# Splitting part of the first FFN's down projection into fp16 high and low halves, and moving the second FFN's first token transposes and low parts earlier

A Trainium2 kernel in raw Bass, reviewed for correctness before it was run.

## The reference

~~~python
import numpy as np
import jax
import jax.numpy as jnp
def _softmax(x, axis=-1):
    return jax.nn.softmax(x, axis=axis)
def _gelu(x):
    return jax.nn.gelu(x, approximate=True)
def _silu(x):
    return jax.nn.silu(x)
def _sigmoid(x):
    return jax.nn.sigmoid(x)
def _layernorm(x, axis=-1, eps=1e-05):
    m = jnp.mean(x, axis=axis, keepdims=True)
    v = jnp.var(x, axis=axis, keepdims=True)
    return (x - m) / jnp.sqrt(v + eps)
def _scatter_add(tgt, idx, src, axis=0):
    return tgt.at[idx].add(src)
def _segment_sum(src, seg, n):
    return jax.ops.segment_sum(src, seg, n)
kernel_name = 'mk_macaron_d1_jaxref_r8_368061'
def setup_inputs(seed: int=0):
    np.random.seed(seed)
    _w = jnp.asarray
    def _L0_attn_setup():
        import jax, jax.numpy as jnp
        import numpy as np
        B, T, D = (8, 512, 128)
        def log_g(x):
            return jnp.where(x >= 0, jnp.log(jnp.maximum(x, 0) + 0.5), -jax.nn.softplus(-x))
        key = jax.random.key(seed)
        kx, kf, ki, kh = jax.random.split(key, 4)
        s = 1.0 / np.sqrt(D).astype(np.float32)
        return {'x': jax.random.normal(kx, (B, T, D), dtype=jnp.float32), 'Wf': jax.random.normal(kf, (D, D), dtype=jnp.float32) * s, 'Wi': jax.random.normal(ki, (D, D), dtype=jnp.float32) * s, 'Wh': jax.random.normal(kh, (D, D), dtype=jnp.float32) * s}
    _L0_attn_in = _L0_attn_setup()
    def _L0_ffn_setup():
        import jax, jax.numpy as jnp
        import numpy as np
        EPS = 1e-08
        def _ternary_linear(x, w):
            alpha = jnp.mean(jnp.abs(w))
            w_t = jnp.sign(w) * (jnp.abs(w) > 0.5 * alpha).astype(w.dtype)
            w_q = w + jax.lax.stop_gradient(w_t - w)
            d = x.shape[-1]
            rms = jnp.sqrt(jnp.sum(x * x, axis=-1, keepdims=True)) / jnp.sqrt(jnp.asarray(d, x.dtype))
            x_norm = x / (rms + EPS)
            return jnp.einsum('bsd,fd->bsf', x_norm, w_q)
        key = jax.random.key(seed)
        k1, k2, k3 = jax.random.split(key, 3)
        d_model, d_ff = (128, 512)
        B, S = (4, 512)
        x = jax.random.normal(k1, (B, S, d_model), dtype=jnp.float32)
        w_up = jax.random.normal(k2, (d_ff, d_model), dtype=jnp.float32) * 0.02
        w_down = jax.random.normal(k3, (d_model, d_ff), dtype=jnp.float32) * 0.02
        return {'x': x, 'w_up': w_up, 'w_down': w_down}
    _L0_ffn_in = _L0_ffn_setup()
    _d = {'L0_attn_x': _L0_attn_in['x'], 'L0_attn_Wf': _L0_attn_in['Wf'], 'L0_attn_Wi': _L0_attn_in['Wi'], 'L0_attn_Wh': _L0_attn_in['Wh'], 'L0_ffn_w_up': _L0_ffn_in['w_up'], 'L0_ffn_w_down': _L0_ffn_in['w_down']}
    _x0 = _d['L0_attn_x']
    _d['L0_attn_x'] = jax.random.normal(jax.random.fold_in(jax.random.key(seed), 1), (32, 256, 128), dtype=_x0.dtype)
    del _x0
    return _d
def reference(L0_attn_x, L0_attn_Wf, L0_attn_Wi, L0_attn_Wh, L0_ffn_w_up, L0_ffn_w_down):
    def _L0_attn_ref(x, Wf, Wi, Wh):
        import jax, jax.numpy as jnp
        import numpy as np
        B, T, D = (8, 512, 128)
        def log_g(x):
            return jnp.where(x >= 0, jnp.log(jnp.maximum(x, 0) + 0.5), -jax.nn.softplus(-x))
        log_f = jax.nn.log_sigmoid(jnp.einsum('btd,ed->bte', x, Wf))
        log_i = jax.nn.log_sigmoid(jnp.einsum('btd,ed->bte', x, Wi))
        log_tilde_h = log_g(jnp.einsum('btd,ed->bte', x, Wh))
        b, t, d = x.shape
        log_h0 = jnp.full((b, 1, d), jnp.log(jnp.float32(0.5)), dtype=x.dtype)
        log_values = jnp.concatenate([log_h0, log_i + log_tilde_h], axis=1)
        a_star = jnp.concatenate([jnp.zeros((b, 1, d), x.dtype), jnp.cumsum(log_f, axis=1)], axis=1)
        log_h0_plus_b_star = jax.lax.associative_scan(jnp.logaddexp, log_values - a_star, axis=1)
        log_h = a_star + log_h0_plus_b_star
        return jnp.exp(log_h)[:, 1:]
    def _L0_ffn_ref(x, w_up, w_down):
        import jax, jax.numpy as jnp
        import numpy as np
        EPS = 1e-08
        def _ternary_linear(x, w):
            alpha = jnp.mean(jnp.abs(w))
            w_t = jnp.sign(w) * (jnp.abs(w) > 0.5 * alpha).astype(w.dtype)
            w_q = w + jax.lax.stop_gradient(w_t - w)
            d = x.shape[-1]
            rms = jnp.sqrt(jnp.sum(x * x, axis=-1, keepdims=True)) / jnp.sqrt(jnp.asarray(d, x.dtype))
            x_norm = x / (rms + EPS)
            return jnp.einsum('bsd,fd->bsf', x_norm, w_q)
        h = jax.nn.gelu(_ternary_linear(x, w_up), approximate=False)
        return _ternary_linear(h, w_down)
    x = L0_attn_x
    x = x + 0.5 * _L0_ffn_ref(_layernorm(x, axis=-1), L0_ffn_w_up, L0_ffn_w_down)
    x = x + _L0_attn_ref(_layernorm(x, axis=-1), L0_attn_Wf, L0_attn_Wi, L0_attn_Wh)
    x = x + 0.5 * _L0_ffn_ref(_layernorm(x, axis=-1), L0_ffn_w_up, L0_ffn_w_down)
    return x
_drawn_inputs = setup_inputs
def setup_inputs(seed=0):
    import zlib
    import numpy as np
    out = dict(_drawn_inputs(seed))
    spreads = {}
    factors = {}
    for name, (base, spread) in spreads.items():
        noise = np.random.default_rng([zlib.crc32(name.encode()), seed]).standard_normal(out[name].shape)
        drawn = base * np.exp(spread * noise) if base else spread * noise
        out[name] = jnp.asarray(drawn.astype(out[name].dtype))
    for name, factor in factors.items():
        out[name] = (out[name] * factor).astype(out[name].dtype)
    return out
~~~

## The kernel before

This version passed the check below.

~~~python
from contextlib import ExitStack
import concourse.bass as bass
from concourse import mybir
F32 = mybir.dt.float32
F16 = mybir.dt.float16
ALU = mybir.AluOpType
ACT = mybir.ActivationFunctionType
AXIS = mybir.AxisListType
P = 128
TILES = 4
GT = TILES * P
LN_EPS = 1e-5
RMS_EPS = 1e-8
H_SPLIT = 256.0
SPLIT = 4096.0
def build_macaron(nc, x_in, w_f, w_i, w_h, w_up, w_down, x_out):
    batch, seq, d = x_in.shape
    dff = w_up.shape[0]
    chunks = dff // P
    groups = batch * seq // GT
    assert d == P and chunks == 4 and GT % seq == 0 and groups % 2 == 0
    x_src = x_in.rearrange("b s d -> (b s) d").rearrange("(n p) d -> p n d", p=P)
    x_dst = x_out.rearrange("b s d -> (b s) d").rearrange("(n p) d -> p n d", p=P)
    with ExitStack() as ctx:
        def sb(name, shape, dt=F32):
            return ctx.enter_context(nc.sbuf_tensor(name, shape, dt))
        def sem(name):
            return ctx.enter_context(nc.semaphore(name))
        X = sb("X", [P, groups * TILES, d])
        ident = sb("ident", [P, P])
        ones = sb("ones", [P, P])
        up_raw = sb("up_raw", [P, chunks, d])
        down_raw = sb("down_raw", [P, dff])
        gate_raw = sb("gate_raw", [P, 3, d])
        below = sb("below", [P, dff])
        up_t = sb("up_t", [P, dff])
        down_t = sb("down_t", [P, dff])
        abs_sum = sb("abs_sum", [P, 2])
        limit = sb("limit", [P, 4])
        up_w = sb("up_w", [P, dff], F16)
        down_w = sb("down_w", [P, chunks, d])
        gate_w = sb("gate_w", [P, 3, d])
        eps_tile = sb("eps_tile", [P, 3, TILES])
        half_tile = sb("half_tile", [P, 8])
        st = [sb(f"st{l}", [P, 2, TILES, 6]) for l in range(3)]
        mv_now = [sb(f"mv_now{l}", [P, 2, TILES, 2]) for l in range(3)]
        rstd = [sb(f"rstd{l}", [P, groups * TILES]) for l in range(3)]
        shift = [sb(f"shift{l}", [P, groups * TILES]) for l in range(3)]
        var_eps = [sb(f"var_eps{l}", [P, 2, 8]) for l in range(3)]
        var_root = [sb(f"var_root{l}", [P, 2, 8]) for l in range(3)]
        ln_den = sb("ln_den", [P, 2, TILES])
        xn = sb("xn", [P, 2, TILES, d])
        xt_hi = sb("xt_hi", [P, 2, GT], F16)
        xt_lo = sb("xt_lo", [P, 2, GT], F16)
        h = sb("h", [P, 2, chunks, GT])
        h_hi = sb("h_hi", [P, 2, 2, GT], F16)
        h_lo = sb("h_lo", [P, 2, 2, GT], F16)
        down_w16 = sb("down_w16", [P, 2, d], F16)
        down_w256 = sb("down_w256", [P, 2, d])
        h_sq = sb("h_sq", [P, chunks, GT])
        h_sq2 = sb("h_sq2", [P, 2, GT])
        q = sb("q", [P, 2, GT])
        ms = sb("ms", [P, 2, TILES])
        rms = sb("rms", [P, 2, TILES])
        rms_den = sb("rms_den", [P, 2, TILES])
        y_scale = sb("y_scale", [P, 2, TILES])
        xt = sb("xt", [P, 2, GT])
        sig = sb("sig", [P, 2, 3, GT])
        cand = sb("cand", [P, 2, GT])
        inject = sb("inject", [P, 2, GT])
        hidden = sb("hidden", [P, 2, GT])
        banks = [ctx.enter_context(nc.psum_tensor(f"bank{n}", [P, GT], F32)) for n in range(2)]
        U01 = ctx.enter_context(nc.psum_tensor("U01", [P, 2, GT], F32))
        U23 = ctx.enter_context(nc.psum_tensor("U23", [P, 2, GT], F32))
        Y = ctx.enter_context(nc.psum_tensor("Y", [P, 2, TILES, d], F32))
        T, S = banks
        U = [U01, U23]
        Z = [[U01[:, 0, :], U01[:, 1, :], U23[:, 0, :]],
             [U23[:, 1, :], Y[:, 0].rearrange("p t d -> p (t d)"), Y[:, 1].rearrange("p t d -> p (t d)")]]
        O = S
        x_loaded = [sem("x_loaded_even"), sem("x_loaded_odd")]
        x_stored = [sem("x_stored_even"), sem("x_stored_odd")]
        w_up_loaded, w_down_loaded, w_gate_loaded = sem("w_up_loaded"), sem("w_down_loaded"), sem("w_gate_loaded")
        consts_set, ident_zero = sem("consts_set"), sem("ident_zero")
        wsum_done, wtotal_done, limit_done = sem("wsum_done"), sem("wtotal_done"), sem("limit_done")
        below_done, ternary_done = sem("below_done"), sem("ternary_done")
        w_turned, w_taken, w_scaled = sem("w_turned"), sem("up_w_taken"), sem("w_scaled")
        other_w_taken = sem("other_w_taken")
        h_hi_done, h_lo_done = sem("h_hi_done"), sem("h_lo_done")
        mv_done = [sem(f"mv_done{l}") for l in range(3)]
        var_set = [sem(f"var_set{l}") for l in range(3)]
        root_done = [sem(f"root_done{l}") for l in range(3)]
        rstd_done = [sem(f"rstd_done{l}") for l in range(3)]
        shift_done = [sem(f"shift_done{l}") for l in range(3)]
        den_done, rms_den_done = sem("den_done"), sem("rms_den_done")
        xn_ready, xt_ready, xt_taken = sem("xn_ready"), sem("xt_ready"), sem("xt_taken")
        hi_ready, up_ready, gelu_done, sq_done = sem("hi_ready"), sem("up_ready"), sem("gelu_done"), sem("sq_done")
        sq2_done, q_ready = sem("sq2_done"), sem("q_ready")
        ssq_ready, ms_taken, rms_ready, y_scale_done = sem("ssq_ready"), sem("ms_taken"), sem("rms_ready"), sem("y_scale_done")
        down_done, ffn_added = sem("down_done"), sem("ffn_added")
        gate_ready, sig_done, cand_done = sem("gate_ready"), sem("sig_done"), sem("cand_done")
        inject_done, scan_done, turned_back, rnn_added = sem("inject_done"), sem("scan_done"), sem("turned_back"), sem("rnn_added")
        block = ctx.enter_context(nc.Block())
        def span(eng, start, stop, loop_from, loop_to, step):
            assert loop_from % 2 == 0 and loop_to % 2 == 0
            for k in range(start, loop_from):
                step(k, k % 2, lambda g: 0 <= g < groups)
            with eng.Fori(loop_from // 2, loop_to // 2) as pair:
                for j in range(2):
                    step(pair * 2 + j, j, lambda g: True)
            for k in range(loop_to, stop):
                step(k, k % 2, lambda g: 0 <= g < groups)
        def wait_alone(eng, *waits):
            if not all(isinstance(value, int) for _, value in waits):
                waits = [(semaphore, eng.snap(value)) for semaphore, value in waits]
                eng.wait_ge(consts_set, 3)
            for semaphore, value in waits:
                eng.wait_ge(semaphore, value)
        def tile_cols(g, n=TILES, t=0):
            return bass.ds(g * TILES + t, n)
        @block.sync
        def _(sp):
            def load(g, par):
                sp.dma_start(X[:, tile_cols(g), :], x_src[:, tile_cols(g), :]).then_inc(x_loaded[par], 16)
            load(0, 0)
            load(1, 1)
            with sp.Fori(1, groups // 2) as pair:
                for j in range(2):
                    sp.wait_ge(x_loaded[j], pair * 16)
                    load(pair * 2 + j, j)
            with sp.Fori(0, groups // 2) as pair:
                for j in range(2):
                    sp.wait_ge(ffn_added, pair * 2 + (groups + 1 + j))
                    g = pair * 2 + j
                    sp.dma_start(x_dst[:, tile_cols(g), :], X[:, tile_cols(g), :]).then_inc(x_stored[j], 16)
            for j in range(2):
                sp.wait_ge(x_stored[j], 16 * (groups // 2))
        @block.gpsimd
        def _(pool):
            nc.gpsimd.memset(ident[:], 0.0).then_inc(ident_zero, 1)
            nc.gpsimd.memset(ones[:], 1.0).then_inc(consts_set, 1)
            nc.gpsimd.memset(half_tile[:], 0.5).then_inc(consts_set, 1)
            for n, value in enumerate((LN_EPS, LN_EPS * SPLIT ** -2, SPLIT ** -2)):
                nc.gpsimd.memset(eps_tile[:, n, :], value).then_inc(consts_set, 1)
            pool.wait_ge(ident_zero, 1)
            nc.gpsimd.affine_select(out=ident[:], in_=ident[:], compare_op=ALU.not_equal, fill=1.0, base=0,
                                    pattern=[[-1, P]], channel_multiplier=1).then_inc(consts_set, 1)
            pool.wait_ge(consts_set, 6)
            def ln_roots(l, g, par):
                pool.wait_ge(mv_done[l], g + 1)
                var = mv_now[l][:, par, :, 1]
                if l == 1:
                    nc.gpsimd.tensor_tensor(var_eps[l][:, par, 0:4], var, eps_tile[:, 0, :], ALU.add).then_inc(var_set[l], 1)
                else:
                    nc.gpsimd.tensor_tensor(var_eps[l][:, par, 4:8], var, eps_tile[:, 2, :], ALU.mult).then_inc(var_set[l], 1)
                    pool.wait_ge(var_set[l], g * 2 + 1)
                    nc.gpsimd.tensor_tensor(var_eps[l][:, par, 0:4], var_eps[l][:, par, 4:8], eps_tile[:, 1, :],
                                            ALU.add).then_inc(var_set[l], 1)
                per = 1 if l == 1 else 2
                pool.wait_ge(var_set[l], g * per + per)
                nc.gpsimd.tensor_tensor(var_root[l][:, par, 0:4 * per], var_eps[l][:, par, 0:4 * per],
                                        half_tile[:, 0:4 * per], ALU.pow).then_inc(root_done[l], 1)
            def rms_root(F, par):
                pool.wait_ge(ms_taken, F + 1)
                nc.gpsimd.tensor_tensor(rms[:, par, :], ms[:, par, :], half_tile[:, 0:TILES],
                                        ALU.pow).then_inc(rms_ready, 1)
            def add_squares(F, par):
                pool.wait_ge(sq2_done, F * 2 + 2)
                if not isinstance(F, int) or F >= 2:
                    pool.wait_ge(ssq_ready, F - 1)
                nc.gpsimd.tensor_tensor(q[:, par, :], h_sq2[:, 0, :], h_sq2[:, 1, :], ALU.add).then_inc(q_ready, 1)
            def ffn1(k, par, on):
                if on(k - 2):
                    ln_roots(1, k - 2, par)
                if on(k - 1):
                    rms_root(k - 1, 1 - par)
                if on(k):
                    add_squares(k, par)
                if on(k + 4):
                    ln_roots(0, k + 4, par)
            def rnn(k, par, on):
                if on(k):
                    pool.wait_ge(cand_done, k + 1)
                    pool.wait_ge(sig_done, k * 3 + 2)
                    nc.gpsimd.tensor_tensor(inject[:, par, :], sig[:, par, 1, :], cand[:, par, :],
                                            ALU.mult).then_inc(inject_done, 1)
                if on(k - 3):
                    ln_roots(2, k - 3, 1 - par)
            def ffn2(k, par, on):
                if on(k - 1):
                    rms_root(k - 1 + groups, 1 - par)
                if on(k):
                    add_squares(k + groups, par)
            span(pool, -4, groups + 2, 2, groups - 4, ffn1)
            span(pool, 0, groups + 3, 4, groups, rnn)
            span(pool, 0, groups + 1, 2, groups, ffn2)
        @block.scalar
        def _(act):
            nc.scalar.dma_start(up_raw[:], w_up.rearrange("(c p) d -> p c d", p=P)).then_inc(w_up_loaded, 16)
            nc.scalar.dma_start(down_raw[:], w_down).then_inc(w_down_loaded, 16)
            for n, w in enumerate((w_h, w_i, w_f)):
                nc.scalar.dma_start(gate_raw[:, n, :], w).then_inc(w_gate_loaded, 16)
            act.preload_act_table(ACT.Gelu)
            def norm(l, g, par):
                older = [(xt_ready, g + l * groups - 1)] if l or not isinstance(g, int) or g >= 2 else []
                wait_alone(act, (shift_done[l], g + 1), *older)
                for t in range(TILES):
                    m = nc.scalar.activation(xn[:, par, t, :], X[:, tile_cols(g, 1, t), :].rearrange("p a d -> p (a d)"),
                                             ACT.Identity, bias=shift[l][:, tile_cols(g, 1, t)],
                                             scale=rstd[l][:, tile_cols(g, 1, t)])
                m.then_inc(xn_ready, 1)
            def high_part(second, g, par):
                act.wait_ge(xt_ready, g + (2 * groups if second else 0) + 1)
                if second or not isinstance(g, int) or g >= 2:
                    act.wait_ge(up_ready, (g + (groups if second else 0)) * 2 - 2)
                nc.scalar.copy(xt_hi[:, par, :], T[:]).then_inc(hi_ready, 1)
            def ffn(second):
                off = groups if second else 0
                def gelu(g, par, half):
                    F = g + off
                    act.wait_ge(up_ready, F * 2 + half + 1)
                    if half == 0 and (second or not isinstance(g, int) or g >= 2):
                        act.wait_ge(down_done, F - 1)
                    nc.scalar.activation(h[:, par, 2 * half:2 * half + 2, :], U[half][:], ACT.Gelu,
                                         scale=1.0 / SPLIT).then_inc(gelu_done, 1)
                def square(g, par, half):
                    F = g + off
                    act.wait_ge(gelu_done, F * 2 + half + 1)
                    if second or not isinstance(g, int) or g >= 1:
                        act.wait_ge(sq2_done, F * 2 + half - 1)
                    nc.scalar.activation(h_sq[:, 2 * half:2 * half + 2, :], h[:, par, 2 * half:2 * half + 2, :],
                                         ACT.Square).then_inc(sq_done, 1)
                def high_half(g, par):
                    act.wait_ge(gelu_done, (g + off) * 2 + 1)
                    nc.scalar.mul(h_hi[:, par], h[:, par, 0:2, :], H_SPLIT).then_inc(h_hi_done, 1)
                def step(k, par, on):
                    if not second and isinstance(k, int) and k == -1:
                        norm(0, 0, 0)
                        act.wait_ge(w_turned, 1)
                        nc.scalar.copy(up_w[:], Y[:, 0].rearrange("p t d -> p (t d)")).then_inc(w_taken, 1)
                    if on(k):
                        gelu(k, par, 0)
                        if second or (isinstance(k, int) and k == 0):
                            gelu(k, par, 1)
                        else:
                            square(k, par, 0)
                            gelu(k, par, 1)
                    if isinstance(k, int) and k == -1:
                        if not second:
                            high_part(second, 0, 0)
                    elif on(k + 1) and not (second and isinstance(k, int) and k == 0):
                        high_part(second, k + 1, 1 - par)
                    elif on(k) and not second and not (isinstance(k, int) and k == 0):
                        copy_turned(0, 0)
                    if on(k):
                        if second:
                            high_half(k, par)
                        if second or (isinstance(k, int) and k == 0):
                            square(k, par, 0)
                        square(k, par, 1)
                    if on(k + 2) and not second:
                        norm(0, k + 2, par)
                    elif on(k) and not second:
                        norm(1, k + 2 - groups, par)
                    if second and isinstance(k, int) and k == -1:
                        high_part(second, 1, 1)
                span(act, -1, groups, 2, groups - 2, step)
            def copy_turned(g, par):
                act.wait_ge(xt_ready, g + groups + 1)
                if not isinstance(g, int) or g >= 2:
                    act.wait_ge(gate_ready, g * 3 - 3)
                nc.scalar.copy(xt[:, par, :], T[:]).then_inc(xt_taken, 1)
            def rnn(k, par, on):
                if on(k):
                    act.wait_ge(gate_ready, k * 3 + 1)
                    if not isinstance(k, int) or k >= 2:
                        act.wait_ge(scan_done, k * 2 - 2)
                    nc.scalar.activation(sig[:, par, 0, :], Z[par][0], ACT.Sigmoid).then_inc(sig_done, 1)
                if on(k + 1) and not (isinstance(k, int) and k < 0):
                    copy_turned(k + 1, 1 - par)
                elif isinstance(k, int) and k == groups - 1:
                    high_part(True, 0, 0)
                if on(k):
                    for n in (1, 2):
                        act.wait_ge(gate_ready, k * 3 + n + 1)
                        nc.scalar.activation(sig[:, par, n, :], Z[par][n], ACT.Sigmoid).then_inc(sig_done, 1)
                if on(k + 3):
                    norm(1, k + 3, 1 - par)
                elif isinstance(k, int) and k < groups - 3 + 3:
                    norm(2, k + 3 - groups, 1 - par)
            ffn(False)
            act.preload_act_table(ACT.Sigmoid)
            span(act, -1, groups, 2, groups - 4, rnn)
            act.preload_act_table(ACT.Gelu)
            act.wait_ge(other_w_taken, 2)
            nc.scalar.copy(down_w16[:], down_w[:, 0:2, :]).then_inc(w_scaled, 1)
            nc.scalar.mul(down_w256[:], down_w[:, 2:4, :], H_SPLIT).then_inc(w_scaled, 1)
            ffn(True)
        @block.tensor
        def _(pe):
            pe.wait_ge(consts_set, 6)
            pe.wait_ge(wsum_done, 2)
            pe.matmul(S[:, 0:2], ones[:], abs_sum[:], start=True, stop=True).then_inc(wtotal_done, 1)
            pe.wait_ge(ternary_done, 1)
            for c in range(chunks):
                t = pe.transpose(Y[:, 0, c, :], up_t[:, c * P:(c + 1) * P], ident[:])
            t.then_inc(w_turned, 1)
            def turn_gate_weights():
                pe.wait_ge(w_gate_loaded, 48)
                pe.wait_ge(limit_done, 1)
                for n in range(3):
                    t = pe.transpose(S[:, n * P:(n + 1) * P], gate_raw[:, n, :], ident[:])
                t.then_inc(w_turned, 1)
            def turn_down_weights():
                pe.wait_ge(ternary_done, 2)
                for c in range(chunks):
                    t = pe.transpose(Y[:, 1, c, :], down_t[:, c * P:(c + 1) * P], ident[:])
                t.then_inc(w_turned, 1)
            def turn(g, par, base):
                pe.wait_ge(xn_ready, g + base + 1)
                if base or not isinstance(g, int) or g >= 1:
                    pe.wait_ge(xt_taken, g + base)
                for t in range(TILES):
                    m = pe.transpose(T[:, t * P:(t + 1) * P], xn[:, par, t, :], ident[:])
                m.then_inc(xt_ready, 1)
            def up(g, par, second):
                F = g + (groups if second else 0)
                pe.wait_ge(xt_taken, g + (2 * groups if second else 0) + 1)
                if not second and isinstance(g, int) and g == 0:
                    pe.wait_ge(w_taken, 1)
                for half in range(2):
                    if second or not isinstance(g, int) or g >= 1:
                        pe.wait_ge(gelu_done, F * 2 + half - 1)
                    if second and isinstance(g, int) and g == 0:
                        pe.wait_ge(sig_done, 3 * groups - 4 + 2 * half)
                        pe.wait_ge(cand_done, groups - 1 + half)
                    for c in range(2):
                        f0 = (2 * half + c) * P
                        pe.matmul(U[half][:, c, :], up_w[:, f0:f0 + P], xt_hi[:, par, :], start=True, stop=False)
                        m = pe.matmul(U[half][:, c, :], up_w[:, f0:f0 + P], xt_lo[:, par, :], start=False, stop=True)
                    m.then_inc(up_ready, 1)
            def sum_features(g, par, second):
                if not second and isinstance(g, int) and g == 0:
                    pe.wait_ge(other_w_taken, 2)
                F = g + (groups if second else 0)
                pe.wait_ge(q_ready, F + 1)
                if second or not isinstance(g, int) or g >= 1:
                    pe.wait_ge(ms_taken, F)
                for t in range(TILES):
                    m = pe.matmul(S[:, t:t + 1], q[:, par, t * P:(t + 1) * P], ones[:, 0:1], start=True, stop=True)
                m.then_inc(ssq_ready, 1)
            def down(g, par, second):
                F = g + (groups if second else 0)
                if second or not isinstance(g, int) or g >= 2:
                    pe.wait_ge(ffn_added, F - 1)
                if second:
                    pe.wait_ge(h_lo_done, g + 1)
                for t in range(TILES):
                    cols = slice(t * P, (t + 1) * P)
                    if second:
                        products = [(half[:, par, c, cols], down_w16[:, c, :]) for c in range(2) for half in (h_hi, h_lo)]
                        products += [(h[:, par, c, cols], down_w256[:, c - 2, :]) for c in range(2, chunks)]
                    else:
                        products = [(h[:, par, c, cols], down_w[:, c, :]) for c in range(chunks)]
                    for n, (tokens, weights) in enumerate(products):
                        m = pe.matmul(Y[:, par, t, :], tokens, weights, start=(n == 0), stop=(n == len(products) - 1))
                m.then_inc(down_done, 1)
            def ffn(second):
                base = 2 * groups if second else 0
                def step(k, par, on):
                    if on(k) and not (second and isinstance(k, int) and k == 0):
                        up(k, par, second)
                    if on(k + 1) and not (second and isinstance(k, int) and k == 0):
                        turn(k + 1, 1 - par, base)
                    elif on(k) and not second:
                        turn(0, 0, groups)
                    if not second and isinstance(k, int) and k == -1:
                        turn_gate_weights()
                    if not second and isinstance(k, int) and k == 0:
                        turn_down_weights()
                    if on(k - 1):
                        if not second and isinstance(k, int) and k == groups:
                            gates(0, 0)
                            turn(1, 1, groups)
                        if second and isinstance(k, int) and k == 1:
                            pe.wait_ge(rnn_added, groups)
                            pe.wait_ge(w_scaled, 2)
                        if not second:
                            sum_features(k - 1, 1 - par, second)
                        down(k - 1, 1 - par, second)
                        if second:
                            sum_features(k - 1, 1 - par, second)
                span(pe, 0 if second else -1, groups + 1, 2, groups - 2, step)
            def gates(g, par):
                pe.wait_ge(xt_taken, g + groups + 1)
                if isinstance(g, int) and g == 0:
                    pe.wait_ge(gelu_done, 2 * groups)
                if not isinstance(g, int) or g >= 2:
                    pe.wait_ge(sig_done, g * 3 - 3)
                    pe.wait_ge(cand_done, g - 1)
                for n in range(3):
                    if isinstance(g, int) and g == 1 and n:
                        pe.wait_ge(ffn_added, groups - 2 + n)
                    pe.matmul(Z[par][n], gate_w[:, n, :], xt[:, par, :], start=True, stop=True).then_inc(gate_ready, 1)
            def rnn(k, par, on):
                if on(k + 1) and not (isinstance(k, int) and k == 0):
                    turn(k + 1, 1 - par, groups)
                elif isinstance(k, int) and k == groups - 1:
                    turn(0, 0, 2 * groups)
                if on(k) and not (isinstance(k, int) and k == 0):
                    gates(k, par)
                if isinstance(k, int) and k == groups:
                    up(0, 0, True)
                if on(k - 2):
                    pe.wait_ge(scan_done, k * 2 - 2)
                    if isinstance(k, int) and k == 2:
                        pe.wait_ge(ms_taken, groups)
                    else:
                        pe.wait_ge(rnn_added, k - 2)
                    for t in range(TILES):
                        m = pe.transpose(O[:, t * P:(t + 1) * P], hidden[:, par, t * P:(t + 1) * P], ident[:])
                    m.then_inc(turned_back, 1)
                if isinstance(k, int) and k == groups:
                    turn(1, 1, 2 * groups)
            ffn(False)
            span(pe, 0, groups + 2, 4, groups - 2, rnn)
            ffn(True)
        @block.vector
        def _(dve):
            vec = nc.vector
            def weight_sum(n):
                dve.wait_ge((w_up_loaded, w_down_loaded)[n], 16)
                vec.tensor_reduce(abs_sum[:, n:n + 1], down_raw[:] if n else up_raw[:].rearrange("p c d -> p (c d)"),
                                  AXIS.X, ALU.add, apply_absolute_value=True).then_inc(wsum_done, 1)
            def weight_limits():
                dve.wait_ge(wtotal_done, 1)
                for n in range(2):
                    for sign in range(2):
                        m = vec.tensor_scalar(limit[:, 2 * n + sign:2 * n + sign + 1], S[:, n:n + 1],
                                              (0.5 if sign == 0 else -0.5) / (dff * d), None, ALU.mult)
                m.then_inc(limit_done, 1)
                dve.wait_ge(limit_done, 1)
            def ternary(n, raw, out):
                if n:
                    dve.wait_ge(ternary_done, n)
                vec.tensor_scalar(below[:], raw, limit[:, 2 * n + 1:2 * n + 2], None, ALU.is_lt).then_inc(below_done, 1)
                dve.wait_ge(below_done, n + 1)
                vec.scalar_tensor_tensor(out=out[:], in0=raw, scalar=limit[:, 2 * n:2 * n + 1], in1=below[:],
                                         op0=ALU.is_gt, op1=ALU.subtract).then_inc(ternary_done, 1)
            def take_gate_weights():
                dve.wait_ge(w_turned, 2)
                vec.tensor_copy(gate_w[:], S[:, 0:3 * d].rearrange("p (g d) -> p g d", d=d)).then_inc(other_w_taken, 1)
            def take_down_weights():
                dve.wait_ge(w_turned, 3)
                vec.tensor_copy(down_w[:], Y[:, 1]).then_inc(other_w_taken, 1)
            def bn(l, g, par, x_written, count):
                wait_alone(dve, (x_written, count))
                for t in range(TILES):
                    vec.bn_stats(st[l][:, par, t, :], X[:, tile_cols(g, 1, t), :])
            def mean_var(l, par):
                for t in range(TILES):
                    m = vec.bn_aggr(mv_now[l][:, par, t, :], st[l][:, par, t, :])
                m.then_inc(mv_done[l], 1)
            def ln_den_step(l, g, par):
                dve.wait_ge(root_done[l], g + 1)
                if l != 1:
                    vec.scalar_tensor_tensor(out=ln_den[:, par, :], in0=var_root[l][:, par, 0:4], scalar=RMS_EPS,
                                             in1=var_root[l][:, par, 4:8], op0=ALU.mult, op1=ALU.add).then_inc(den_done, 1)
            def ln_rstd_step(l, g, par, den_count):
                if l != 1:
                    dve.wait_ge(den_done, den_count)
                vec.reciprocal(rstd[l][:, tile_cols(g)],
                               var_root[l][:, par, 0:4] if l == 1 else ln_den[:, par, :]).then_inc(rstd_done[l], 1)
            def ln_shift_step(l, g, par):
                dve.wait_ge(rstd_done[l], g + 1)
                vec.scalar_tensor_tensor(out=shift[l][:, tile_cols(g)], in0=mv_now[l][:, par, :, 0], scalar=-1.0,
                                         in1=rstd[l][:, tile_cols(g)], op0=ALU.mult, op1=ALU.mult).then_inc(shift_done[l], 1)
            def norm(l, g, par):
                dve.wait_ge(shift_done[l], g + 1)
                dve.wait_ge(xt_ready, g + l * groups - 1)
                for t in range(TILES):
                    m = vec.tensor_scalar(xn[:, par, t, :], X[:, tile_cols(g, 1, t), :].rearrange("p a d -> p (a d)"),
                                          rstd[l][:, tile_cols(g, 1, t)], shift[l][:, tile_cols(g, 1, t)],
                                          ALU.mult, ALU.add)
                m.then_inc(xn_ready, 1)
            def low_part(g, par, l):
                dve.wait_ge(hi_ready, g + (groups if l else 0) + 1)
                vec.tensor_tensor(xt_lo[:, par, :], T[:], xt_hi[:, par, :], ALU.subtract).then_inc(xt_taken, 1)
            def low_half(g, par):
                dve.wait_ge(h_hi_done, g + 1)
                vec.scalar_tensor_tensor(out=h_lo[:, par], in0=h[:, par, 0:2, :], scalar=H_SPLIT, in1=h_hi[:, par],
                                         op0=ALU.mult, op1=ALU.subtract).then_inc(h_lo_done, 1)
            def sum_squares(F, half):
                dve.wait_ge(sq_done, F * 2 + half + 1)
                if not isinstance(F, int) or F >= 1:
                    dve.wait_ge(q_ready, F)
                vec.tensor_tensor(h_sq2[:, half, :], h_sq[:, 2 * half, :], h_sq[:, 2 * half + 1, :],
                                  ALU.add).then_inc(sq2_done, 1)
            def mean_square(F, par):
                dve.wait_ge(ssq_ready, F + 1)
                vec.tensor_scalar(ms[:, par, :], S[:, 0:TILES], 1.0 / dff, None, ALU.mult).then_inc(ms_taken, 1)
            def y_den_step(F, par, times=2.0):
                dve.wait_ge(rms_ready, F + 1)
                vec.tensor_scalar(rms_den[:, par, :], rms[:, par, :], RMS_EPS, times, ALU.add, ALU.mult).then_inc(rms_den_done, 1)
            def y_scale_step(F, par):
                dve.wait_ge(rms_den_done, F + 1)
                vec.reciprocal(y_scale[:, par, :], rms_den[:, par, :]).then_inc(y_scale_done, 1)
            def y_add_step(F, g, par):
                dve.wait_ge(y_scale_done, F + 1)
                dve.wait_ge(down_done, F + 1)
                for t in range(TILES):
                    xt_ = X[:, tile_cols(g, 1, t), :].rearrange("p a d -> p (a d)")
                    m = vec.scalar_tensor_tensor(out=xt_, in0=Y[:, par, t, :], scalar=y_scale[:, par, t:t + 1], in1=xt_,
                                                 op0=ALU.mult, op1=ALU.add)
                m.then_inc(ffn_added, 1)
            def candidate(g, par):
                dve.wait_ge(sig_done, g * 3 + 1)
                if not isinstance(g, int) or g >= 2:
                    dve.wait_ge(inject_done, g - 1)
                vec.scalar_tensor_tensor(out=cand[:, par, :], in0=Z[par][0], scalar=0.5, in1=sig[:, par, 0, :],
                                         op0=ALU.add, op1=ALU.max).then_inc(cand_done, 1)
            def ffn1(k, par, on):
                if isinstance(k, int) and k == groups + 1:
                    candidate(0, 0)
                if on(k - 2):
                    y_den_step(k - 2, par)
                if on(k + 2):
                    ln_den_step(0, k + 2, par)
                if on(k - 2):
                    y_scale_step(k - 2, par)
                if on(k + 2):
                    ln_rstd_step(0, k + 2, par, k + 3)
                if on(k - 2):
                    y_add_step(k - 2, k - 2, par)
                if on(k + 2):
                    ln_shift_step(0, k + 2, par)
                if on(k - 2):
                    bn(1, k - 2, par, ffn_added, k - 1)
                if on(k + 4):
                    bn(0, k + 4, par, x_loaded[par], (k + 4) * 8 + (8 if par else 16))
                dve.drain()
                if on(k - 2):
                    mean_var(1, par)
                if on(k + 4):
                    mean_var(0, par)
                if isinstance(k, int) and k == 0:
                    take_gate_weights()
                    low_part(1, 1, 0)
                if on(k):
                    sum_squares(k, 0)
                if isinstance(k, int) and k == 0:
                    take_down_weights()
                if on(k - 3):
                    ln_den_step(1, k - 3, 1 - par)
                    ln_rstd_step(1, k - 3, 1 - par, 0)
                if on(k - 1):
                    mean_square(k - 1, 1 - par)
                if on(k + 1) and not (isinstance(k, int) and k <= 0):
                    low_part(k + 1, 1 - par, 0)
                if on(k - 3):
                    ln_shift_step(1, k - 3, 1 - par)
                if on(k):
                    sum_squares(k, 1)
            def rnn(k, par, on):
                if isinstance(k, int) and k == groups - 1:
                    low_part(0, 0, 2)
                    candidate(k, par)
                if on(k - 5):
                    ln_den_step(2, k - 5, 1 - par)
                if on(k - 3):
                    dve.wait_ge(turned_back, k - 2)
                    cols = tile_cols(k - 3)
                    vec.tensor_tensor(X[:, cols, :], O[:].rearrange("p (t d) -> p t d", d=d), X[:, cols, :],
                                      ALU.add).then_inc(rnn_added, 1)
                if on(k - 5):
                    ln_rstd_step(2, k - 5, 1 - par, groups + k - 4)
                if on(k - 3):
                    bn(2, k - 3, 1 - par, rnn_added, k - 2)
                if on(k - 5):
                    ln_shift_step(2, k - 5, 1 - par)
                if on(k - 3):
                    dve.drain()
                    mean_var(2, 1 - par)
                if on(k - 1):
                    dve.wait_ge(inject_done, k)
                    dve.wait_ge(sig_done, k * 3)
                    if not isinstance(k, int) or k >= 3:
                        dve.wait_ge(turned_back, k - 2)
                    for b in range(GT // seq):
                        cols = slice(b * seq, (b + 1) * seq)
                        vec.tensor_tensor_scan(hidden[:, 1 - par, cols], sig[:, 1 - par, 2, cols],
                                               inject[:, 1 - par, cols], 0.5, ALU.mult, ALU.add).then_inc(scan_done, 1)
                if on(k) and not (isinstance(k, int) and k == groups - 1):
                    candidate(k, par)
                if isinstance(k, int) and k == groups:
                    low_part(1, 1, 2)
            def ffn2(k, par, on):
                if on(k + 2) and not (isinstance(k, int) and k + 2 < 3):
                    norm(2, k + 2, par)
                if on(k - 2):
                    y_den_step(k - 2 + groups, par, 2.0 * H_SPLIT)
                    y_scale_step(k - 2 + groups, par)
                    y_add_step(k - 2 + groups, k - 2, par)
                if on(k + 1) and not (isinstance(k, int) and k == 0):
                    low_part(k + 1, 1 - par, 2)
                if on(k):
                    low_half(k, par)
                if on(k - 1):
                    mean_square(k - 1 + groups, 1 - par)
                if isinstance(k, int) and k < 2:
                    ln_den_step(2, k + groups - 2, par)
                    ln_rstd_step(2, k + groups - 2, par, 2 * groups - 1 + k)
                    ln_shift_step(2, k + groups - 2, par)
                if on(k):
                    sum_squares(k + groups, 0)
                    sum_squares(k + groups, 1)
            def ln_scales(g, par):
                ln_den_step(0, g, par)
                ln_rstd_step(0, g, par, g + 1)
                ln_shift_step(0, g, par)
            bn(0, 0, 0, x_loaded[0], 16)
            dve.drain()
            mean_var(0, 0)
            weight_sum(0)
            weight_sum(1)
            bn(0, 1, 1, x_loaded[1], 16)
            weight_limits()
            ln_scales(0, 0)
            ternary(0, up_raw[:].rearrange("p c d -> p (c d)"), up_t)
            dve.drain()
            mean_var(0, 1)
            bn(0, 2, 0, x_loaded[0], 32)
            low_part(0, 0, 0)
            ln_scales(1, 1)
            dve.drain()
            mean_var(0, 0)
            bn(0, 3, 1, x_loaded[1], 32)
            dve.drain()
            mean_var(0, 1)
            ternary(1, down_raw[:], down_t)
            span(dve, 0, groups + 3, 4, groups - 4, ffn1)
            span(dve, 1, groups + 3, 6, groups - 2, rnn)
            span(dve, 0, groups + 2, 2, groups - 2, ffn2)
def kernel(**inputs):
    import numpy as np
    import concourse.bacc as bacc
    from concourse.bass_utils import run_bass_kernel_spmd as run
    names = ["L0_attn_x", "L0_attn_Wf", "L0_attn_Wi", "L0_attn_Wh", "L0_ffn_w_up", "L0_ffn_w_down"]
    nc = bacc.Bacc("TRN2", target_bir_lowering=False, num_devices=1)
    arrays, args = {}, []
    for name in names:
        a = np.ascontiguousarray(inputs[name])
        arrays[f"in_{name}"] = a
        args.append(nc.dram_tensor(f"in_{name}", a.shape, mybir.dt.from_np(a.dtype), kind="ExternalInput").ap())
    out = nc.dram_tensor("out_x", arrays["in_L0_attn_x"].shape, F32, kind="ExternalOutput").ap()
    build_macaron(nc, *args, out)
    return run(nc, [arrays], core_ids=[0]).results[0]["out_x"]
~~~

## The change

In the first FFN, chunk 0 of the hidden activations for the first two token tiles is split into an fp16 high part (ScalarE) and an fp16 residual (GpSimd). The down projection can then use two fp16 matmuls there instead of one fp32 matmul, with an fp16 copy of the ternary weights made beside the fp32 one. At the RNN-to-FFN boundary, PE turns token group 1 before turning the RNN result back, and VectorE takes its low part before the last scan. The second FFN's inputs are thus ready sooner.

~~~diff
--- before.py
+++ after.py
@@ -85,8 +85,10 @@
         wsum_done, wtotal_done, limit_done = sem("wsum_done"), sem("wtotal_done"), sem("limit_done")
         below_done, ternary_done = sem("below_done"), sem("ternary_done")
         w_turned, w_taken, w_scaled = sem("w_turned"), sem("up_w_taken"), sem("w_scaled")
         other_w_taken = sem("other_w_taken")
+        down_w16a = sb("down_w16a", [P, 1, d], F16)
+        a_hi_done, a_lo_done = sem("a_hi_done"), sem("a_lo_done")
         h_hi_done, h_lo_done = sem("h_hi_done"), sem("h_lo_done")
         mv_done = [sem(f"mv_done{l}") for l in range(3)]
         var_set = [sem(f"var_set{l}") for l in range(3)]
         root_done = [sem(f"root_done{l}") for l in range(3)]
@@ -174,8 +176,11 @@
                     ln_roots(1, k - 2, par)
                 if on(k - 1):
                     rms_root(k - 1, 1 - par)
                 if on(k):
+                    pool.wait_ge(a_hi_done, k + 1)
+                    nc.gpsimd.tensor_tensor(h_lo[:, par, 0, 0:256], h[:, par, 0, 0:256], h_hi[:, par, 0, 0:256], ALU.subtract).then_inc(a_lo_done, 1)
+                if on(k):
                     add_squares(k, par)
                 if on(k + 4):
                     ln_roots(0, k + 4, par)
             def rnn(k, par, on):
@@ -254,8 +259,11 @@
                         copy_turned(0, 0)
                     if on(k):
                         if second:
                             high_half(k, par)
+                        else:
+                            if not isinstance(k,int) or k >= 2: act.wait_ge(a_lo_done, k-1)
+                            nc.scalar.copy(h_hi[:, par, 0, 0:256], h[:, par, 0, 0:256]).then_inc(a_hi_done, 1)
                         if second or (isinstance(k, int) and k == 0):
                             square(k, par, 0)
                         square(k, par, 1)
                     if on(k + 2) and not second:
@@ -352,8 +360,10 @@
             def down(g, par, second):
                 F = g + (groups if second else 0)
                 if second or not isinstance(g, int) or g >= 2:
                     pe.wait_ge(ffn_added, F - 1)
+                if not second:
+                    pe.wait_ge(a_lo_done, g + 1)
                 if second:
                     pe.wait_ge(h_lo_done, g + 1)
                 for t in range(TILES):
                     cols = slice(t * P, (t + 1) * P)
@@ -361,8 +371,10 @@
                         products = [(half[:, par, c, cols], down_w16[:, c, :]) for c in range(2) for half in (h_hi, h_lo)]
                         products += [(h[:, par, c, cols], down_w256[:, c - 2, :]) for c in range(2, chunks)]
                     else:
                         products = [(h[:, par, c, cols], down_w[:, c, :]) for c in range(chunks)]
+                        if t * P < 256:
+                            products = [(h_hi[:, par, 0, cols], down_w16a[:, 0, :]), (h_lo[:, par, 0, cols], down_w16a[:, 0, :])] + products[1:]
                     for n, (tokens, weights) in enumerate(products):
                         m = pe.matmul(Y[:, par, t, :], tokens, weights, start=(n == 0), stop=(n == len(products) - 1))
                 m.then_inc(down_done, 1)
             def ffn(second):
@@ -410,8 +422,9 @@
                 if on(k) and not (isinstance(k, int) and k == 0):
                     gates(k, par)
                 if isinstance(k, int) and k == groups:
                     up(0, 0, True)
+                    turn(1, 1, 2 * groups)
                 if on(k - 2):
                     pe.wait_ge(scan_done, k * 2 - 2)
                     if isinstance(k, int) and k == 2:
                         pe.wait_ge(ms_taken, groups)
@@ -419,10 +432,8 @@
                         pe.wait_ge(rnn_added, k - 2)
                     for t in range(TILES):
                         m = pe.transpose(O[:, t * P:(t + 1) * P], hidden[:, par, t * P:(t + 1) * P], ident[:])
                     m.then_inc(turned_back, 1)
-                if isinstance(k, int) and k == groups:
-                    turn(1, 1, 2 * groups)
             ffn(False)
             span(pe, 0, groups + 2, 4, groups - 2, rnn)
             ffn(True)
         @block.vector
@@ -451,9 +462,10 @@
                 dve.wait_ge(w_turned, 2)
                 vec.tensor_copy(gate_w[:], S[:, 0:3 * d].rearrange("p (g d) -> p g d", d=d)).then_inc(other_w_taken, 1)
             def take_down_weights():
                 dve.wait_ge(w_turned, 3)
-                vec.tensor_copy(down_w[:], Y[:, 1]).then_inc(other_w_taken, 1)
+                vec.tensor_copy(down_w[:], Y[:, 1])
+                vec.tensor_copy(down_w16a[:], Y[:, 1, 0:1]).then_inc(other_w_taken, 1)
             def bn(l, g, par, x_written, count):
                 wait_alone(dve, (x_written, count))
                 for t in range(TILES):
                     vec.bn_stats(st[l][:, par, t, :], X[:, tile_cols(g, 1, t), :])
@@ -580,8 +592,10 @@
                     ln_shift_step(2, k - 5, 1 - par)
                 if on(k - 3):
                     dve.drain()
                     mean_var(2, 1 - par)
+                if isinstance(k, int) and k == groups:
+                    low_part(1, 1, 2)
                 if on(k - 1):
                     dve.wait_ge(inject_done, k)
                     dve.wait_ge(sig_done, k * 3)
                     if not isinstance(k, int) or k >= 3:
@@ -591,10 +605,8 @@
                         vec.tensor_tensor_scan(hidden[:, 1 - par, cols], sig[:, 1 - par, 2, cols],
                                                inject[:, 1 - par, cols], 0.5, ALU.mult, ALU.add).then_inc(scan_done, 1)
                 if on(k) and not (isinstance(k, int) and k == groups - 1):
                     candidate(k, par)
-                if isinstance(k, int) and k == groups:
-                    low_part(1, 1, 2)
             def ffn2(k, par, on):
                 if on(k + 2) and not (isinstance(k, int) and k + 2 < 3):
                     norm(2, k + 2, par)
                 if on(k - 2):
~~~

## The check

The check is the build for the chip, then a run in the instruction-level simulator with its race detector on. The run must end, and the outputs must be finite and agree with the reference within bounds. The ways it can end:

A. it passes
B. a data race: two accesses to the same memory (SBUF, PSUM or DRAM) that nothing orders, a PSUM bank conflict among them
C. a semaphore race: a wait that different increments can meet, or an increment or clear that is not ordered with a wait and can change what the wait sees
D. deadlock or hang: instructions wait on each other for ever, whether the build finds the cycle, the simulator stops, or the run times out
E. NaN or inf turns up in an output or on the way
F. wrong values: finite, but they differ from the reference by more than the check allows
G. a read of memory that was never written or still holds another tile's data, or an access out of bounds
H. the build refuses the kernel: no space, an operand or instruction that the hardware rules do not allow, or a check of the builder such as low-precision accumulation
I. the chip stops the program with an error

## The review, before the run

With these shapes `groups` is 16. The risk lies in the new buffers' ordering, then in the moved boundary work.

**h_hi, written by ScalarE.** In the first FFN it is read by GpSimd and PE. Before trip k rewrites a half, `gelu(k, par, 0)` has waited `down_done >= k-1`, so `down(k-2)` is finished. `a_lo_done >= k-1` covers the GpSimd reader. Safe.

**h_lo, written by GpSimd.** The wait `a_hi_done >= k+1` carries `down_done >= k-1` through ScalarE, so PE's older read is over. In the second FFN, `low_half` is ordered through PE, `gelu` and `h_hi_done`. Safe.

**h, read by GpSimd.** `gelu(k+2)` overwrites it only after `down(k)`, which waits `a_lo_done >= k+1`. Safe.

**h, read by the new ScalarE copy.** The source was written by ScalarE's own `gelu(k, par, 0)`. The new line has no `gelu_done` wait; its only wait is `a_lo_done`, and only from k = 2.
- For k = 1 to 15 the step runs `gelu(k,0)`, `square(k,0)`, `gelu(k,1)`, `high_part` (at k = 15 `copy_turned(0, 0)`), then the copy. `square` waits `gelu_done >= 2k+1`, so the copy is covered.
- For k = 0 the other branch runs: `gelu(0,0)`, `gelu(0,1)`, `high_part(False,1,1)`, the copy, and only then `square(0,0)` with its `gelu_done >= 1`. The wait comes after the read.

Could another wait order it at k = 0? `gelu(0,1)` waits `up_ready >= 2`, and `up` skips its `gelu_done` wait when g = 0. `high_part` waits `xt_ready >= 2`, from `turn(1,1,0)`. That needs `xn_ready >= 2` (a norm issued before any gelu) and `xt_taken >= 1` (`low_part(0)`). None of these follows `gelu_done = 1`.

So `h[:, 0, 0, 0:256]` is a same-engine read after write with nothing between but program order. Program order on a pipelined engine does not order a read behind an earlier write. The VectorE page of the Trainium skill records stale same-engine reads without a semaphore, including a ScalarE accumulator output.

The passing version guards every such case: `square` and `high_half` wait on ScalarE's own `gelu_done`, `ternary` waits `below_done`, and `dve.drain()` precedes `mean_var`. That consistency suggests the detector demands it. Two intervening ScalarE instructions would probably hide the fault in values, but they are not an ordering edge.

**Counts.** `a_hi_done` and `a_lo_done` each have one producer and 16 increments. Waits reach 16 at most. Safe.

**Deadlock in FFN 1.** GpSimd's `a_hi_done` wait sits before `add_squares(k)`, which already needed ScalarE's later `square(k,1)`. PE's `a_lo_done` is implied by the `q_ready` wait in `sum_features`. No new cycle.

**Down weights.** Two VectorE copies read `Y[:, 1]`, and the later one increments `other_w_taken`. In-order completion covers the first, the convention the kernel already uses. PE waits for 2 in `sum_features(0)`, before `down(0)`. Safe.

**Boundary move.** PE at k = 16 needs `xn_ready >= 34` (`norm(2,1)` on ScalarE) and `xt_taken >= 33` (VectorE step 15). The moved `low_part(1,1,2)` needs `hi_ready >= 18`, which needs `xt_ready >= 34`. PE gives that before its `scan_done >= 30` and `rnn_added >= 14` waits. ScalarE's path there needs `scan_done` only up to 28. No cycle. T is free because `xt_taken = 33` follows both of its readers.

**Shapes, space, numerics.** `t * P < 256` selects tiles 0 and 1, matching columns 0:256. Ternary weights are exact in fp16, and the residual leaves an error far below tolerance. Mixed fp16 and fp32 products in one PSUM group already ran in the second FFN. `down_w16a` adds 256 bytes per partition. Mixed dtypes on GpSimd's subtract are a small build risk.

The least trusted place is the new `nc.scalar.copy(h_hi[:, par, 0, 0:256], ...)` at k = 0.

A 0.17, B 0.75, C 0.01, D 0.02, E 0.005, F 0.015, G 0.01, H 0.015, I 0.005.

Forecast: B.

## The result

The version failed with a data race.

~~~text
RaceCondition: Single-core race (core 0)
READ(h) without proper synchronization with prior op WRITE(h) which is Activation instruction #16, but this READ is only synchronized with Activation instructions through #15.
Prior Instruction I-487 : ACT Activation wait:S[up_ready]>=1 out=[dt.float32@h_set:[[4096, 128], [1, 1024]]] in=[dt.float32@U01_set:[[1024, 128], [1, 1024]], 0, 0.000244140625, 0] func=ActivationFunctionType.Gelu  update:S[gelu_done]++1
Current Instruction I-492 : ACT TensorCopy out=[dt.float16@h_hi_set:[[2048, 128], [1, 256]]] in=[dt.float32@h_set:[[4096, 128], [1, 256]]]  update:S[a_hi_done]++1
Prior Instruction Traceback:
  File 
~~~

## The repair

A later version passed the same check. Against the failing version:

~~~diff
--- before.py
+++ after.py
@@ -262,6 +262,7 @@
                             high_half(k, par)
                         else:
                             if not isinstance(k,int) or k >= 2: act.wait_ge(a_lo_done, k-1)
+                            act.wait_ge(gelu_done, k*2+1)
                             nc.scalar.copy(h_hi[:, par, 0, 0:256], h[:, par, 0, 0:256]).then_inc(a_hi_done, 1)
                         if second or (isinstance(k, int) and k == 0):
                             square(k, par, 0)
@@ -300,7 +301,7 @@
             act.preload_act_table(ACT.Sigmoid)
             span(act, -1, groups, 2, groups - 4, rnn)
             act.preload_act_table(ACT.Gelu)
-            act.wait_ge(other_w_taken, 2)
+            act.wait_ge(other_w_taken, 3)
             nc.scalar.copy(down_w16[:], down_w[:, 0:2, :]).then_inc(w_scaled, 1)
             nc.scalar.mul(down_w256[:], down_w[:, 2:4, :], H_SPLIT).then_inc(w_scaled, 1)
             ffn(True)
@@ -349,7 +350,7 @@
                     m.then_inc(up_ready, 1)
             def sum_features(g, par, second):
                 if not second and isinstance(g, int) and g == 0:
-                    pe.wait_ge(other_w_taken, 2)
+                    pe.wait_ge(other_w_taken, 3)
                 F = g + (groups if second else 0)
                 pe.wait_ge(q_ready, F + 1)
                 if second or not isinstance(g, int) or g >= 1:
@@ -463,7 +464,7 @@
                 vec.tensor_copy(gate_w[:], S[:, 0:3 * d].rearrange("p (g d) -> p g d", d=d)).then_inc(other_w_taken, 1)
             def take_down_weights():
                 dve.wait_ge(w_turned, 3)
-                vec.tensor_copy(down_w[:], Y[:, 1])
+                vec.tensor_copy(down_w[:], Y[:, 1]).then_inc(other_w_taken, 1)
                 vec.tensor_copy(down_w16a[:], Y[:, 1, 0:1]).then_inc(other_w_taken, 1)
             def bn(l, g, par, x_written, count):
                 wait_alone(dve, (x_written, count))
~~~

## Which parts matter

Each of these was run through the same check:

- only the part of the repair at lines 265 to 265 (from `nc.scalar.copy(h_hi[:, par, 0, 0:256], h[:, par, 0, 0:256]).then_inc(a`) of the failing version: passed the check
- only the part of the repair at lines 303 to 303 (from `act.wait_ge(other_w_taken, 2)`) of the failing version: failed with a data race, as before
- only the part of the repair at lines 352 to 352 (from `pe.wait_ge(other_w_taken, 2)`) of the failing version: failed with a data race, as before
- only the part of the repair at lines 466 to 466 (from `vec.tensor_copy(down_w[:], Y[:, 1])`) of the failing version: failed with a data race, as before

## Why

**The fault.** The change adds a ScalarE copy to the first FFN:

`nc.scalar.copy(h_hi[:, par, 0, 0:256], h[:, par, 0, 0:256]).then_inc(a_hi_done, 1)`

Its source was written by `gelu(k, par, 0)` on the same engine. The only wait added beside it is on `a_lo_done`, and that one starts at k = 2. The copy therefore needs an earlier wait or an explicit drain on ScalarE that orders it behind that gelu.

For k = 1 to 15 this holds. The step issues `square(k, par, 0)` before `gelu(k, par, 1)`, and `square` waits `gelu_done >= 2k + 1`.

For k = 0 it does not hold. The branch `if second or (isinstance(k, int) and k == 0)` issues both gelus with no square between them. The order on ScalarE is:
1. `gelu(0, 0, 0)`, which waits `up_ready >= 1`.
2. `gelu(0, 0, 1)`, which waits `up_ready >= 2`.
3. `high_part(False, 1, 1)`, which waits `xt_ready >= 2`.
4. The new copy.
5. `square(0, 0, 0)`, which holds the first wait for `gelu_done >= 1`, one step too late.

The tool's message matches this trip. I-487 is a Gelu into `h` that waits `up_ready>=1`; the formula `F * 2 + half + 1` gives 1 only for F = 0 and half = 0. I-492 is the fp16 copy from `h` and shows no wait.

"Only synchronized with Activation instructions through #15" also fits. `xt_ready >= 2` comes from `turn(1, ...)`, which waits `xn_ready >= 2`. That count is raised by the last activation of `norm(0, 1, ...)`, and in ScalarE's code `gelu(0, 0, 0)` is the next instruction after it. So the proved order stops one instruction short of the gelu, which the message calls #16.

**The repair.** `act.wait_ge(gelu_done, k*2+1)` in front of the copy is the cure. At k = 0 it waits for 1, the count that `gelu(0, 0, 0)` raises on completion, so the read is ordered behind the write. Applied alone, it passed the check. It adds a real completion wait and so does not merely silence the checker. For k = 1 to 15 it repeats a wait that `square` has already made.

**The lines with no part in it.** The other three edits give `vec.tensor_copy(down_w[:], Y[:, 1])` its own increment and raise both `other_w_taken` waits from 2 to 3. The passing run of the first edit left these lines as they were in the failing version. So the check accepted these two VectorE copies with an increment on the later one alone.

Each of the three edits, applied alone, failed with the data race as before. Those runs do not show how each edit would behave with the race removed. For example, raising one wait to 3 while only two increments exist would leave that wait unmet; this is not run with the race cured.

**What is not settled.** The values the kernel would have produced with the unordered read are not shown, because the run ended on the race. The moved `turn(1, 1, 2 * groups)` and `low_part(1, 1, 2)`, and the GpSimd subtract, are unchanged in the version that passed, so they are not at fault.

## On a chip

Harm on a chip is possible but not shown. The VectorE page of the Trainium skill reports stale same-engine reads when no semaphore stands between two consecutive operations, and names a ScalarE accumulator output among them; it also says that one intervening VectorE operation removed the effect. Here the code puts a second gelu and the `xt_hi` copy between the write and the read, so the data may well have landed in practice, but nothing shown guarantees this for ScalarE.

## The review in hindsight

The review named the cause and chose the right letter. The deciding step was to trace the two branches of the ScalarE step separately: for k = 1 to 15 "`square` waits `gelu_done >= 2k+1`, so the copy is covered", while at k = 0 "The wait comes after the read".

It then tested the waits that stand on ScalarE between the gelu and the copy at k = 0: `up_ready` and `xt_ready`, and behind the latter `xn_ready` and `xt_taken`. It found that none follows `gelu_done = 1`. The tool's "only synchronized with Activation instructions through #15" agrees with that chain, which ends at the norm just before the gelu.

It also used the neighbouring code as evidence: `square`, `high_half` and `ternary` wait on their own engine's semaphores. It cleared the single increment on the pair of down-weight copies by in-order completion, and the check accepted this in the run of the `gelu_done` line alone.

## What to carry to other kernels

When an instruction is added that reads what the same engine wrote earlier, find the completion wait or the explicit drain that stands before it; program order did not satisfy the race detector here, even with two instructions in between. Check this on every path separately, peeled first trips above all, because a neighbouring instruction's wait may come before the new read in the loop and after it in the peeled trip. An increment on the later of two VectorE copies passed the check as cover for both; where a writer has no increment of its own, check which later instruction of its engine carries the one that the reader waits for.
